# A change to a kernel

A Trainium2 kernel in Tile for eight cores. Each change is traced through the code before it is run; then its result is given, and at the end why.

## The inputs

From the reference program:

~~~python
kernel_name = 'mk_adaln_d1_jaxref_r4_e1bc7a'
_drawn_inputs = setup_float32
def setup_float32(seed: int=0):
    np.random.seed(seed)
    _w = jnp.asarray
    def _L0_attn_setup():
        import jax, jax.numpy as jnp
        import numpy as np
        B, S, HID = (4, 256, 256)
        H, D = (16, 64)
        NEG_INF = -10000000000.0
        def rope_alternate(inputs, position, min_timescale=1.0, max_timescale=10000.0):
            d = inputs.shape[-1]
            half = d // 2
            fraction = 2.0 * jnp.arange(half, dtype=jnp.float32) / d
            timescale = min_timescale * (max_timescale / min_timescale) ** fraction
            sinusoid = position[:, :, None, None] / timescale
            sin, cos = (jnp.sin(sinusoid), jnp.cos(sinusoid))
            first, second = jnp.split(inputs, 2, axis=-1)
            return jnp.concatenate([(first * cos - second * sin).astype(inputs.dtype), (second * cos + first * sin).astype(inputs.dtype)], axis=-1)
        key = jax.random.key(0)
        k1, k2, k3 = jax.random.split(key, 3)
        x = jax.random.normal(k1, (B, S, HID), dtype=jnp.float32)
        wqkv = jax.random.normal(k2, (HID, 3 * H * D), dtype=jnp.float32) * (1.0 / np.sqrt(HID))
        wo = jax.random.normal(k3, (H * D, HID), dtype=jnp.float32) * (1.0 / np.sqrt(H * D))
        return {'x': x, 'wqkv': wqkv, 'wo': wo}
    _L0_attn_in = _L0_attn_setup()
    def _L0_ffn_setup():
        import jax, jax.numpy as jnp
        import numpy as np
        NUM_EXPERTS = 8
        HIDDEN = 256
        FFN = 1024
        BATCH = 2
        SEQ = 512
        key = jax.random.key(0)
        k_x, k_g, k_u, k_d = jax.random.split(key, 4)
        scale_in = 1.0 / np.sqrt(HIDDEN)
        scale_mid = 1.0 / np.sqrt(FFN)
        return {'hidden_states': jax.random.normal(k_x, (BATCH, SEQ, HIDDEN), dtype=jnp.float32), 'Wg': jax.random.normal(k_g, (NUM_EXPERTS, HIDDEN, FFN), dtype=jnp.float32) * scale_in, 'Wu': jax.random.normal(k_u, (NUM_EXPERTS, HIDDEN, FFN), dtype=jnp.float32) * scale_in, 'Wd': jax.random.normal(k_d, (NUM_EXPERTS, FFN, HIDDEN), dtype=jnp.float32) * scale_mid}
    _L0_ffn_in = _L0_ffn_setup()
    _L0_c = _w((lambda *s: np.random.randn(*s).astype(np.float32) * 0.05)(8, 256))
    _L0_wmod = _w((lambda *s: np.random.randn(*s).astype(np.float32) * 0.05)(256, 6 * 256) * 256 ** (-0.5))
    _d = {'L0_attn_x': _L0_attn_in['x'], 'L0_attn_wqkv': _L0_attn_in['wqkv'], 'L0_attn_wo': _L0_attn_in['wo'], 'L0_ffn_Wg': _L0_ffn_in['Wg'], 'L0_ffn_Wu': _L0_ffn_in['Wu'], 'L0_ffn_Wd': _L0_ffn_in['Wd'], 'L0_c': _L0_c, 'L0_wmod': _L0_wmod}
    _x0 = _d['L0_attn_x']
    _d['L0_attn_x'] = jax.random.normal(jax.random.fold_in(jax.random.key(0), 1), (8, 512, 256), dtype=_x0.dtype)
    del _x0
    return _d
def setup_float32(seed=0):
    import zlib
    import numpy as np
    out = dict(_drawn_inputs(seed))
    spreads = {}
    factors = {}
    for name, (base, spread) in spreads.items():
        noise = np.random.default_rng([zlib.crc32(name.encode()), seed]).standard_normal(out[name].shape)
        drawn = base * np.exp(spread * noise) if base else spread * noise
        out[name] = jnp.asarray(drawn.astype(out[name].dtype))
    for name, factor in factors.items():
        out[name] = (out[name] * factor).astype(out[name].dtype)
    return out
def setup_inputs():
    return {k: jnp.asarray(v).astype(jnp.bfloat16) for k, v in setup_float32(0).items()}
~~~

## The kernel

This version passes the check below.

~~~python
import contextlib
import numpy as np
import ml_dtypes
import concourse.bass as bass
import concourse.tile as tile
from concourse import mybir
BF16 = mybir.dt.bfloat16
F32 = mybir.dt.float32
ALU = mybir.AluOpType
ACTF = mybir.ActivationFunctionType
P = 128
S = 512
NB = 4
HID = 256
KC = 2
H = 16
D = 64
FQ = H * D
E = 8
FFN = 1024
FT = FFN // P
EPS = 1e-5
def input_shard_spec():
    b = ("core_a", "core_b", "hbm")
    return {"L0_attn_x": (b, None, None), "L0_c": (b, None)}
def _rope_tables():
    half = D // 2
    fraction = 2.0 * np.arange(half, dtype=np.float64) / D
    timescale = 10000.0**fraction
    ang = np.arange(S, dtype=np.float64)[None, :] / timescale[:, None]
    cos, sin = np.cos(ang), np.sin(ang)
    ct = np.concatenate([cos] * 4, axis=0)
    st = np.concatenate([sin] * 4, axis=0)
    t = np.stack([ct, st, -st], axis=1).reshape(P, 3, 2, S // 2)
    return np.ascontiguousarray(t.transpose(0, 2, 1, 3)).reshape(P, 3 * S).astype(ml_dtypes.bfloat16)
class DstSplit:
    def __init__(self, parts):
        self.parts = parts
    def __getitem__(self, key):
        p, k, cols = key
        n = S // len(self.parts)
        a = cols.start // n
        return self.parts[a][p, k, cols.start - a * n : cols.stop - a * n]
def kernel(tc, ins, outs):
    nc = tc.nc
    x_d, wqkv_d, wo_d = ins["L0_attn_x"], ins["L0_attn_wqkv"], ins["L0_attn_wo"]
    wg_d, wu_d, wd_d = ins["L0_ffn_Wg"], ins["L0_ffn_Wu"], ins["L0_ffn_Wd"]
    c_d, wmod_d = ins["L0_c"], ins["L0_wmod"]
    out = outs[0]
    rope_d = nc.inline_tensor(_rope_tables(), name="rope_tables")
    with contextlib.ExitStack() as stack:
        stack.enter_context(tc.manual_schedule())
        cp = stack.enter_context(tc.sbuf_pool(name="const", bufs=1))
        ps = stack.enter_context(tc.psum_pool(name="ps", bufs=1))
        def bank(tag, shape, dtype, bufs=1):
            return ps.tile(shape, dtype, name=tag, tag=tag, bufs=bufs)
        x_sb = cp.tile([P, NB, HID], BF16, name="x_sb")
        c_sb = cp.tile([P, KC], BF16, name="c_sb")
        wmod_sb = cp.tile([P, KC, 6 * HID], BF16, name="wmod_sb", tag="W6")
        wqk_sb = cp.tile([P, KC, 2 * FQ], BF16, name="wqk_sb", tag="QK8")
        wv_sb = cp.tile([P, KC, FQ], BF16, name="wv_sb", tag="W4")
        rope_sb = cp.tile([P, 2, 3, S // 2], BF16, name="rope_sb")
        wo_sb = cp.tile([P, FT, HID], BF16, name="wo_sb")
        def load_x(eng, hb):
            eng.dma_start(out=x_sb[:, 2 * hb : 2 * hb + 2], in_=x_d[0, hb * 256 : (hb + 1) * 256].rearrange("(i p) d -> p i d", p=P))
        def load_wmod(eng, lo, hi):
            eng.dma_start(out=wmod_sb[:, :, lo:hi], in_=wmod_d[:, lo:hi].rearrange("(k p) f -> p k f", p=P))
        def load_wqkv(eng, lo, hi):
            dst = wqk_sb[:, :, lo:hi] if hi <= 2 * FQ else wv_sb[:, :, lo - 2 * FQ : hi - 2 * FQ]
            eng.dma_start(out=dst, in_=wqkv_d[:, lo:hi].rearrange("(k p) f -> p k f", p=P))
        def load_rope(a):
            nc.sync.dma_start(out=rope_sb[:, a], in_=rope_d[:, a * 3 * S // 2 : (a + 1) * 3 * S // 2].rearrange("p (t s) -> p t s", t=3))
        load_x(nc.sync, 0)
        nc.scalar.dma_start(out=c_sb[:], in_=c_d[0].rearrange("(k p) -> p k", p=P))
        load_wmod(nc.sync, 0, 512)
        load_wqkv(nc.sync, FQ, FQ + S)
        load_wqkv(nc.sync, 0, S)
        load_rope(0)
        load_x(nc.sync, 1)
        load_wqkv(nc.sync, FQ + S, 2 * FQ)
        load_wqkv(nc.sync, S, FQ)
        load_wqkv(nc.sync, 2 * FQ, 3 * FQ)
        load_wmod(nc.sync, 512, 1536)
        load_rope(1)
        nc.sync.dma_start(out=wo_sb[:], in_=wo_d.rearrange("(k p) f -> p k f", p=P))
        wg_sb = [cp.tile([P, KC, FFN], BF16, name=f"wg{e}") for e in range(E)]
        wu_sb = [cp.tile([P, KC, FFN], BF16, name=f"wu{e}") for e in range(E)]
        wd_sb = [cp.tile([P, FT, HID], BF16, name=f"wd{e}") for e in range(E)]
        def load_expert(e, what):
            dst, src = ((wg_sb, wg_d), (wu_sb, wu_d), (wd_sb, wd_d))[what]
            nc.sync.dma_start(out=dst[e][:], in_=src[e].rearrange("(k p) f -> p k f", p=P))
        for what in range(2):
            load_expert(0, what)
        wsrc = cp.tile([P, S], BF16, name="wsrc", tag="M1")
        def fill(tile_, n):
            for _ in range(n):
                nc.tensor.matmul(tile_[:], lhsT=wsrc[:, :P], rhs=wsrc[:, : tile_.shape[1]], start=True, stop=True)
        nc.vector.memset(wsrc[:], 0.0)
        ident = cp.tile([P, P], BF16, name="ident")
        nc.gpsimd.memset(ident[:], 0.0)
        nc.gpsimd.affine_select(out=ident[:], in_=ident[:], compare_op=ALU.not_equal, fill=1.0, base=0, pattern=[[-1, P]], channel_multiplier=1)
        mask = cp.tile([P, S], BF16, name="mask")
        nc.gpsimd.memset(mask[:], 0.0)
        nc.gpsimd.affine_select(out=mask[:, S - P : S], in_=mask[:, S - P : S], compare_op=ALU.is_ge, fill=-8e10, base=0, pattern=[[-1, P]], channel_multiplier=1)
        mhalf = cp.tile([P, NB], F32, name="mhalf")
        nc.gpsimd.memset(mhalf[:], -0.5)
        wk = stack.enter_context(tc.sbuf_pool(name="work", bufs=2))
        st = cp.tile([P, NB, 6], F32, name="st")
        mv = cp.tile([P, 2, NB, 2], F32, name="mv")
        rs = cp.tile([P, 2, NB], F32, name="rs")
        def layer_norm_T(src, blocks, dstT, which):
            layer_norm_stats(src, blocks, which)
            layer_norm_apply(src, blocks, dstT, which)
        def layer_norm_stats(src, blocks, which, later=False):
            b0, b1 = blocks[0], blocks[-1] + 1
            sbs = {b: wk.tile([P, 6], F32, name="bst", tag="bst") for b in blocks}
            for b in blocks:
                nc.vector.bn_stats(sbs[b][:], src[:, b, :])
            for b in blocks:
                nc.vector.bn_aggr(mv[:, which, b, :], sbs[b][:])
            nc.vector.tensor_scalar(rs[:, which, b0:b1], in0=mv[:, which, b0:b1, 1], scalar1=EPS, scalar2=None, op0=ALU.add)
            if later:
                return lambda: nc.gpsimd.tensor_tensor(rs[:, which, b0:b1], in0=rs[:, which, b0:b1], in1=mhalf[:, b0:b1], op=ALU.pow)
            nc.gpsimd.tensor_tensor(rs[:, which, b0:b1], in0=rs[:, which, b0:b1], in1=mhalf[:, b0:b1], op=ALU.pow)
        def layer_norm_xn(src, b, which):
            xn = wk.tile([P, HID], BF16, name="xn")
            nc.vector.tensor_scalar(xn[:], in0=src[:, b, :], scalar1=mv[:, which, b, 0:1], scalar2=rs[:, which, b : b + 1], op0=ALU.subtract, op1=ALU.mult)
            return xn
        def layer_norm_tr(xn, tag="mx", pad=0):
            if pad:
                fill(bank(tag, [P, S], F32, 2 if tag in "gu" else 1), pad)
            tp = bank(tag, [P, KC, P], BF16, 2 if tag in "gu" else 1)
            for k in range(KC):
                nc.tensor.transpose(tp[:, k, :], xn[:, k * P : (k + 1) * P], ident[:])
            return tp
        def layer_norm_x(src, b, which, tag="mx", pad=0):
            return layer_norm_tr(layer_norm_xn(src, b, which), tag, pad)
        def layer_norm_affine(tp, b, dstT, which, on_dve=False, split=False):
            for k in range(KC):
                if on_dve or (split and k == 1):
                    nc.vector.tensor_scalar(dstT[:, k, b * P : (b + 1) * P], in0=tp[:, k, :], scalar1=modT[which][:, 2 + k : 3 + k], scalar2=modT[which][:, k : k + 1], op0=ALU.mult, op1=ALU.add)
                    continue
                nc.scalar.activation(dstT[:, k, b * P : (b + 1) * P], tp[:, k, :], ACTF.Identity, scale=modT[which][:, 2 + k : 3 + k], bias=modT[which][:, k : k + 1])
        def layer_norm_apply(src, blocks, dstT, which, tag="mx"):
            for b in blocks:
                layer_norm_affine(layer_norm_x(src, b, which, tag), b, dstT, which)
        HS = S // 2
        qT = [cp.tile([P, H // 4, 2, HS], BF16, name=f"qT{a}", tag=f"qT{a}") for a in range(2)]
        kT = [cp.tile([P, H // 4, 2, HS], BF16, name=f"kT{a}") for a in range(2)]
        v_sb = [cp.tile([P, H, D + 1], BF16, name=f"v{b}", tag=f"v{b}") for b in range(NB)]
        for b in range(NB):
            nc.gpsimd.memset(v_sb[b][:, :, D : D + 1], 1.0)
        hT = [cp.tile([P, KC, HS], BF16, name=f"hT{a}") for a in range(2)]
        h2T = [cp.tile([P, KC, P], BF16, name=f"h2T{b}") for b in range(NB)]
        x1 = [cp.tile([P, HID], F32, name=f"x1{b}") for b in range(NB)]
        def qk_unit(a, which, tg, dve_add=False, tag="g"):
            dst, base = ((kT[a], FQ), (qT[a], 0))[which]
            A = bank(tag, [P, 2, HS], F32, 2)
            for s_ in range(2):
                c0 = base + (2 * tg + s_) * P
                for k in range(KC):
                    nc.tensor.matmul(A[:, s_, :], lhsT=wperm[:, k, c0 : c0 + P], rhs=hT[a][:, k, :], start=(k == 0), stop=(k == KC - 1))
            a_sb = wk.tile([P, 2, HS], BF16, name="a_sb", tag="hh", bufs=4)
            def evac():
                nc.scalar.copy(a_sb[:], A[:])
            def rope():
                t1 = wk.tile([P, 2, HS], BF16, name="t1", tag="s")
                t2 = wk.tile([P, 2, HS], BF16, name="t2", tag="u_sb")
                nc.vector.tensor_tensor(t1[:], in0=a_sb[:], in1=rope_sb[:, a, 0, :].unsqueeze(1).to_broadcast([P, 2, HS]), op=ALU.mult)
                nc.vector.tensor_tensor(t2[:], in0=a_sb[:], in1=rope_sb[:, a, 1:3, :], op=ALU.mult)
                (nc.vector if dve_add else nc.gpsimd).tensor_tensor(dst[:, tg, :, :], in0=t1[:], in1=t2[:, ::-1, :], op=ALU.add)
            return evac, rope
        def v_unit(b, hh, later=False, tag="g"):
            a = b // 2
            vp = bank(tag, [P, S], F32, 2)
            for k in range(KC):
                nc.tensor.matmul(vp[:], lhsT=hT[a][:, k, (b % 2) * P : (b % 2 + 1) * P], rhs=wv_sb[:, k, hh * S : (hh + 1) * S], start=(k == 0), stop=(k == KC - 1))
            def evac(eng=nc.scalar.copy):
                eng(v_sb[b][:, hh * 8 : (hh + 1) * 8, :D], vp[:].rearrange("p (h d) -> p h d", d=D))
            if later:
                return evac
            evac()
        by_head = {}
        def head_copy(name, src, lo, hi):
            if name not in by_head:
                if name == "q":
                    by_head[name] = cp.tile([P, H // 4, 2, HS], BF16, name="qR", tag="qT0")
                elif not by_head.get("kk"):
                    by_head["kk"] = cp.tile([P, 2, H // 4, 2, HS], BF16, name="kR", tag="QK8")
                    for a in range(2):
                        by_head[f"k{a}"] = by_head["kk"][:, a]
            dst = by_head[name]
            for j, s_ in order[lo:hi]:
                d0 = (j % 2) * 64 + s_ * 32
                (nc.sync.dma_start if name == "q" else nc.vector.tensor_copy)(out=dst[d0 : d0 + 32, :, j // 2, :], in_=src[j * 32 : j * 32 + 32, :, s_, :])
        order = [(j, s_) for j in range(4) for s_ in range(2)]
        GH = 4
        pads = {(0, 1): 1, (0, 3): 1}
        class Attn:
            def __init__(self, i, wide, late=99):
                self.i, self.W = i, (i + 1) * P
                self.done = 0
                self.wide, self.late = wide, late
                self.nmax = wk.tile([P, H], F32, name="nmax")
                self.rc = wk.tile([P, H], F32, name="rc")
                self.cx = wk.tile([P, H, D], BF16, name="cx", bufs=1)
                self.lgs, self.mls, self.pTs, self.cps, self.ctps = {}, {}, {}, {}, {}
            def mx(self, shape, dtype):
                return bank("acc" if self.wide and shape[1] == GH else "mx", shape, dtype)
            def lg(self, p):
                i, W = self.i, self.W
                if i == 0 and p in (1, 3):
                    banks = [bank(t, [P, S], F32) for t in ("mx", "acc")]
                elif i == 0 and p % 2:
                    banks = [bank("u", [P, S], F32, 2) for _ in range(2)]
                else:
                    banks = [bank(f"lg{o}", [P, S], F32) for o in range(2)]
                fill(banks[0], pads.get((i, p), 0))
                tg, j0 = p // 2, (p % 2) * 2
                if i >= 2:
                    for half in range(2):
                        c0, c1 = half * HS, min(W, (half + 1) * HS)
                        for o in range(2):
                            r0 = o * 64
                            nc.tensor.matmul(banks[o][:, c0:c1], lhsT=by_head["q"][r0 : r0 + 64, tg, p % 2, (i % 2) * P : (i % 2 + 1) * P], rhs=by_head[f"k{half}"][r0 : r0 + 64, tg, p % 2, : c1 - c0], start=True, stop=True, tile_position=(r0, 0))
                    self.lgs[p] = banks
                    return
                for half in range((i + 2) // 2):
                    c0, c1 = half * HS, min(W, (half + 1) * HS)
                    for s_ in range(2):
                        for o in range(2):
                            r0 = (j0 + o) * 32
                            nc.tensor.matmul(banks[o][:, c0:c1], lhsT=qT[i // 2][r0 : r0 + 32, tg, s_, (i % 2) * P : (i % 2 + 1) * P], rhs=kT[half][r0 : r0 + 32, tg, s_, : c1 - c0], start=(s_ == 0), stop=(s_ == 1), tile_position=(r0, 0))
                self.lgs[p] = banks
            def ttr(self, p):
                W = self.W
                if self.wide:
                    pair = wk.tile([P, 2, HS], F32, name="mlp", tag="ml")
                    tiles = [pair[:, o, :] for o in range(2)]
                else:
                    tiles = [wk.tile([P, S], F32, name="ml", tag="ml") for o in range(2)]
                for o, lg in enumerate(self.lgs.pop(p)):
                    h = 2 * p + o
                    nc.vector.tensor_tensor_reduce(out=tiles[o][:, :W], in0=lg[:, :W], in1=mask[:, S - W : S], scale=-0.125, scalar=3.0e38, op0=ALU.add, op1=ALU.min, accum_out=self.nmax[:, h : h + 1])
                    self.mls[h] = tiles[o]
            def ptr(self, g):
                tp = bank("u", [P, GH, P], BF16, 2)
                for j in range(GH):
                    nc.tensor.transpose(tp[:, j, :], self.prall[:, g * GH + j, :], ident[:])
                pT = wk.tile([P, GH, P], BF16, name="pT", tag="pT")
                nc.scalar.copy(pT[:], tp[:])
                self.pTs[g] = pT
            def ex(self, p, no_dma=False):
                i, W = self.i, self.W
                if p % 2 == 0:
                    if i > 0:
                        self.pr = wk.tile([P, GH, W], BF16, name="pr", tag="pr")
                    else:
                        if p == 0:
                            self.prall = wk.tile([P, H, W], BF16, name="prall", tag="pr")
                        self.pr = self.prall[:, 2 * p : 2 * p + GH, :]
                for o in range(2):
                    h = 2 * p + o
                    nc.scalar.activation(self.pr[:, h % GH, :], self.mls.pop(h)[:, :W], ACTF.Exp, scale=-1.0, bias=self.nmax[:, h : h + 1])
                if no_dma:
                    next_load(self, p)
                elif p % 2:
                    pT = wk.tile([P, GH * (i + 1), P], BF16, name="pT", tag="t" if self.i == 0 and p % 4 == 1 else "pT")
                    nc.sync.dma_start_transpose(pT[:], self.pr[:, :, :].rearrange("p g w -> p (g w)"))
                    next_load(self, p)
                    self.pTs[p // 2] = pT
            def pv(self, g, tag=None):
                i, pT = self.i, self.pTs.pop(g)
                cps = bank(tag, [P, GH, D + 1], F32, 2 if tag in "gu" else 1) if tag else self.mx([P, GH, D + 1], F32)
                for j in range(GH):
                    h = g * GH + j
                    for kb in range(i + 1):
                        nc.tensor.matmul(cps[:, j, :], lhsT=pT[:, j * (i + 1) + kb, :], rhs=v_sb[kb][:, h, :], start=(kb == 0), stop=(kb == i))
                self.cps[g] = cps
            def cxn(self, g):
                cps = self.cps.pop(g)
                sl = slice(g * GH, (g + 1) * GH)
                nc.vector.reciprocal(self.rc[:, sl], cps[:, :, D])
                nc.vector.tensor_tensor(self.cx[:, sl, :], in0=cps[:, :, :D], in1=self.rc[:, sl].unsqueeze(2).to_broadcast([P, GH, D]), op=ALU.mult)
            def ctp(self, g):
                cxf = self.cx[:].rearrange("p h d -> p (h d)")
                if self.wide and g == 3:
                    ctp = bank("acc", [P, 2, P], BF16)
                elif self.wide:
                    if g == 0:
                        self.ctall = bank("mx", [P, FT, P], BF16)
                    ctp = self.ctall[:, 2 * g : 2 * g + 2, :]
                else:
                    ctp = self.mx([P, 2, P], BF16)
                if g == 0:
                    self.cxT = wk.tile([P, FT, P], BF16, name="cxT", bufs=1)
                for k in range(2):
                    nc.tensor.transpose(ctp[:, k, :], cxf[:, (2 * g + k) * P : (2 * g + k + 1) * P], ident[:])
                self.ctps[g] = ctp
            def ctd(self, g):
                if g == 0:
                    self.cxT = wk.tile([P, FT, P], BF16, name="cxT", bufs=1)
                nc.sync.dma_start_transpose(self.cxT[:, 2 * g : 2 * g + 2, :], self.cx[:, g * GH : (g + 1) * GH, :].rearrange("p h d -> p (h d)"))
            def cte(self, g):
                nc.scalar.copy(self.cxT[:, 2 * g : 2 * g + 2], self.ctps.pop(g)[:, :2, :])
            def wo(self, ks=range(FT)):
                if self.done == 0:
                    self.wop = bank("u", [P, HID], F32, 2) if self.wide else bank("mx", [P, HID], F32)
                for k in ks:
                    nc.tensor.matmul(self.wop[:], lhsT=self.cxT[:, k, :], rhs=wo_sb[:, k, :], start=(self.done == 0), stop=(self.done == FT - 1))
                    self.done += 1
            def res(self):
                i, wop = self.i, self.wop
                tmp = wk.tile([P, HID], F32, name="tmp1", tag="tmp", bufs=1)
                nc.vector.tensor_tensor(tmp[:], in0=wop[:], in1=gates[:, 0, :], op=ALU.mult)
                nc.vector.scalar_tensor_tensor(x1[i][:], in0=tmp[:], scalar=4.0, in1=x_sb[:, i, :], op0=ALU.mult, op1=ALU.add)
                layer_norm_stats(X1(), [i], 1)
        class X1:
            def __getitem__(self, key):
                return x1[key[1]][:, :]
        LAG = 2
        class Ffn:
            def __init__(self, units):
                self.units = units
                self.hh, self.acc = {}, {}
                self.seen = {}
            def up(self, n):
                blk, e, f = self.units[n]
                g = bank("g", [P, 4, P], F32, 2)
                u = bank("u", [P, 4, P], F32, 2)
                for dstp, w in ((g, wg_sb[e]), (u, wu_sb[e])):
                    for j in range(4):
                        for k in range(KC):
                            nc.tensor.matmul(dstp[:, j, :], lhsT=w[:, k, (f + j) * P : (f + j + 1) * P], rhs=h2T[blk][:, k, :], start=(k == 0), stop=(k == KC - 1))
                self.g, self.u = g, u
                self.t = wk.tile([P, 4, P], F32, name="t")
                nc.scalar.activation(self.t[:], g[:], ACTF.Tanh, scale=0.5)
            def last(self, n):
                blk, e, f = self.units[n]
                gs = [bank("g", [P, 2, P], F32, 2), bank("lg1", [P, 2, P], F32)]
                us = [bank("u", [P, 2, P], F32, 2), bank("mx", [P, 2, P], F32)]
                for dsts, w in ((gs, wg_sb[e]), (us, wu_sb[e])):
                    for j in range(4):
                        for k in range(KC):
                            nc.tensor.matmul(dsts[j // 2][:, j % 2, :], lhsT=w[:, k, (f + j) * P : (f + j + 1) * P], rhs=h2T[blk][:, k, :], start=(k == 0), stop=(k == KC - 1))
                ts = [wk.tile([P, 2, P], F32, name="t_half", tag="t") for _ in range(2)]
                ss = [wk.tile([P, 2, P], BF16, name="s_half", tag="s") for _ in range(2)]
                hh = wk.tile([P, 4, P], BF16, name="hh", bufs=4)
                for h in range(2):
                    nc.scalar.activation(ts[h][:], gs[h][:], ACTF.Tanh, scale=0.5)
                for h in range(2):
                    nc.vector.scalar_tensor_tensor(ss[h][:], in0=ts[h][:], scalar=1.0, in1=gs[h][:], op0=ALU.add, op1=ALU.mult)
                for h in range(2):
                    nc.vector.tensor_tensor(hh[:, 2 * h : 2 * h + 2, :], in0=ss[h][:], in1=us[h][:], op=ALU.mult)
                self.hh[n] = hh
            def residual(self, b):
                rg = wk.tile([P, HID], F32, name="rg", tag="ml")
                y = wk.tile([P, HID], F32, name="y", tag="ml")
                hl = [wk.tile([P, HID], BF16, name=f"hl{q}", tag="xn") for q in range(2)]
                def mm():
                    for q in range(2):
                        nc.tensor.matmul(self.acc[b][:, b % 2, :], lhsT=ident[:], rhs=hl[q][:], start=False, stop=False, skip_group_check=True)
                return (
                    lambda: nc.vector.reciprocal(rg[:], gates[:, 1, :]),
                    lambda: nc.vector.scalar_tensor_tensor(y[:], in0=x1[b][:], scalar=0.5, in1=rg[:], op0=ALU.mult, op1=ALU.mult),
                    lambda: nc.vector.tensor_copy(hl[0][:], y[:]),
                    lambda: nc.vector.tensor_tensor(hl[1][:], in0=y[:], in1=hl[0][:], op=ALU.subtract),
                    mm,
                )
            def gate(self, n, mode):
                s = wk.tile([P, 4, P], BF16, name="s")
                hh = wk.tile([P, 4, P], BF16, name="hh", bufs=4)
                if mode != "psum":
                    u_sb = wk.tile([P, 4, P], BF16, name="u_sb")
                    nc.scalar.copy(u_sb[:], self.u[:])
                nc.vector.scalar_tensor_tensor(s[:], in0=self.t[:], scalar=1.0, in1=self.g[:], op0=ALU.add, op1=ALU.mult)
                if mode != "psum":
                    (nc.gpsimd if mode == "pool" else nc.vector).tensor_tensor(hh[:], in0=s[:], in1=u_sb[:], op=ALU.mult)
                else:
                    nc.vector.tensor_tensor(hh[:], in0=s[:], in1=self.u[:], op=ALU.mult)
                self.hh[n] = hh
            def down(self, n):
                if n < 0:
                    return
                blk, e, f = self.units[n]
                hh = self.hh.pop(n)
                a = (0, 0, 2, 3)[blk]
                first = a not in self.acc
                if first:
                    self.acc[a] = bank(("acc", None, "lg0", "acc")[a], [P, 2, HID], F32)
                self.seen[blk] = self.seen.get(blk, 0) + 1
                for j in range(4):
                    nc.tensor.matmul(self.acc[a][:, blk % 2, :], lhsT=hh[:, j, :], rhs=wd_sb[e][:, f + j, :], start=(first and j == 0), stop=(self.seen[blk] == 2 * E and j == 3), skip_group_check=True)
        mines = {}
        def finish_direct(acc, b):
            a = b // 2
            nc.vector.scalar_tensor_tensor(mines[a][:, b % 2, :], in0=acc[:, b % 2, :], scalar=2.0, in1=gates[:, 1, :], op0=ALU.mult, op1=ALU.mult)
        def finish_evac(acc, b, add):
            a = b // 2
            if a not in mines:
                mines[a] = cp.tile([P, 2, HID], BF16, name=f"mine{a}", tag=f"M{a}")
            tmp = wk.tile([P, HID], F32, name="tmp2", tag="tmp", bufs=1)
            nc.vector.scalar_tensor_tensor(tmp[:], in0=acc[:, b % 2, :], scalar=2.0, in1=gates[:, 1, :], op0=ALU.mult, op1=ALU.mult)
            add.tensor_tensor(mines[a][:, b % 2, :], in0=tmp[:], in1=x1[b][:], op=ALU.add)
        def finish_last(b, tag):
            mine = mines[b // 2][:, b % 2, :]
            every = cp.tile([P, 8, HID], BF16, name="every_last", tag=tag)
            with tc.collective(replica_groups=[list(range(8))], shared_outs=[every[:]], sems=2) as cc:
                parts = [slice(h * 64, (h + 1) * 64) for h in range(2)]
                incs = [cc.remote_dma_broadcast_einops(every[sl], mine[sl], remote_sem=cc.sems[h], repeat="R p f -> S p R f") for h, sl in enumerate(parts)]
                for h, sl in enumerate(parts):
                    cc.wait_inc(cc.sems[h], incs[h], acquire=[every[sl]])
            for h, sl in enumerate(parts):
                (nc.scalar if h else nc.sync).dma_start(out=out[:, b * P + h * 64 : b * P + (h + 1) * 64].rearrange("r p d -> p r d"), in_=every[sl])
        def finish_blocks(blocks, tag, last=False):
            nb = len(blocks)
            c0 = blocks[0] % 2
            mine = mines[blocks[0] // 2][:, c0 : c0 + nb, :]
            every = cp.tile([P, 8, nb * HID], BF16, name=f"every{blocks[0]}", tag=tag)
            with tc.collective(replica_groups=[list(range(8))], shared_outs=[every[:]], sems=1) as cc:
                (recv,) = cc.sems
                inc = cc.remote_dma_broadcast_einops(every[:], mine.rearrange("p b d -> p (b d)"), remote_sem=recv, repeat="R p f -> S p R f")
                cc.wait_inc(recv, inc, acquire=[every[:]])
            r0 = blocks[0] * P
            for q in range(2):
                for b in range(nb):
                    (nc.scalar if last and q else nc.sync).dma_start(out=out[q * 4 : q * 4 + 4, r0 + b * P : r0 + (b + 1) * P].rearrange("r p d -> p r d"), in_=every[:, q * 4 : q * 4 + 4, b * HID : (b + 1) * HID])
        warm = bank("acc", [P, S], F32)
        def warm_up(n, warm=warm):
            warm = warm or bank("g", [P, S], F32, 2)
            for _ in range(n):
                nc.tensor.matmul(warm[:], lhsT=wsrc[:, :P], rhs=wsrc[:], start=True, stop=True)
        warm_up(8)
        layer_norm_stats(x_sb, [0, 1], 0)
        sc = cp.tile([P, KC], BF16, name="sc")
        scb = cp.tile([P, 2, KC, P], BF16, name="scb", tag="M0")
        modT = [cp.tile([P, 4], F32, name=f"modT{j}") for j in range(2)]
        gates = cp.tile([P, 2, HID], F32, name="gates")
        if True:
            th = wk.tile([P, KC], F32, name="th", bufs=1)
            nc.scalar.activation(th[:], c_sb[:], ACTF.Tanh, scale=0.5)
            tw = wk.tile([P, KC], F32, name="tw", bufs=1)
            nc.vector.scalar_tensor_tensor(tw[:], in0=th[:], scalar=1.0, in1=c_sb[:], op0=ALU.add, op1=ALU.mult)
            nc.vector.tensor_scalar(sc[:], in0=tw[:], scalar1=0.5, scalar2=None, op0=ALU.mult)
            lo = wk.tile([P, KC], F32, name="lo", bufs=1)
            nc.vector.scalar_tensor_tensor(lo[:], in0=tw[:], scalar=0.5, in1=sc[:], op0=ALU.mult, op1=ALU.subtract)
            nc.vector.tensor_copy(scb[:, 0], sc[:].unsqueeze(2).to_broadcast([P, KC, P]))
            nc.vector.tensor_copy(scb[:, 1], lo[:].unsqueeze(2).to_broadcast([P, KC, P]))
        def mod_columns(j0, vecs, tag="mx"):
            mp = bank(tag, [P, 4], F32, 2 if tag in "gu" else 1)
            for j, vec in enumerate(vecs):
                for hh in range(KC):
                    for k in range(KC):
                        nc.tensor.matmul(mp[:, 2 * j + hh : 2 * j + hh + 1], lhsT=wmod_sb[:, k, vec * HID + hh * P : vec * HID + hh * P + P], rhs=sc[:, k : k + 1], start=(k == 0), stop=(k == KC - 1))
            m = modT[j0 // 4]
            nc.vector.tensor_copy(m[:, 0:2], mp[:, 0:2])
            nc.vector.tensor_scalar(m[:, 2:4], in0=mp[:, 2:4], scalar1=1.0, scalar2=None, op0=ALU.add)
        mod_columns(0, (0, 1))
        warm_up(2)
        tps = [layer_norm_x(x_sb, b, 0, f"lg{b}") for b in range(2)]
        warm_up(4)
        wperm = cp.tile([P, KC, 2 * FQ], BF16, name="wperm", tag="W8")
        def build_wperm(base, hf, eng):
            c0 = base + hf * S
            for k in range(KC):
                src = wqk_sb[:, k, c0 : c0 + S].rearrange("p (g j s c) -> p s g j c", g=2, j=4, s=2)
                dst = wperm[:, k, c0 : c0 + S].rearrange("p (g s j c) -> p s g j c", g=2, s=2, j=4)
                for s_ in range(2):
                    eng.tensor_copy(dst[:, s_], src[:, s_])
        def gate_mm(j, later=False):
            vec = (2, 5)[j]
            gp = bank("g", [P, HID], F32, 2)
            for q in range(2):
                for k in range(KC):
                    nc.tensor.matmul(gp[:], lhsT=scb[:, q, k, :], rhs=wmod_sb[:, k, vec * HID : (vec + 1) * HID], start=(q == 0 and k == 0), stop=(q == 1 and k == KC - 1))
            if later:
                return lambda: nc.scalar.copy(gates[:, j, :], gp[:])
            nc.scalar.copy(gates[:, j, :], gp[:])
        def gate_fix(j):
            g_ = gates[:, j, :]
            sg = wk.tile([P, HID], F32, name="sg", tag="tmp", bufs=1)
            nc.gpsimd.tensor_scalar(sg[:], in0=g_, scalar1=0.0, scalar2=0.5, op0=ALU.is_ge, op1=ALU.subtract)
            nc.gpsimd.tensor_tensor(g_, in0=sg[:], in1=g_, op=ALU.mult)
            nc.gpsimd.tensor_scalar(g_, in0=g_, scalar1=0.125, scalar2=None, op0=ALU.max)
            nc.gpsimd.tensor_tensor(g_, in0=g_, in1=sg[:], op=ALU.mult)
        loads = [(0, 2)] + [(e, w) for e in range(1, E) for w in range(3)]
        def slot_load():
            load_expert(*loads.pop(0))
        def next_load(at, p):
            n = 1 if at.i == 1 else 6 if at.i == 0 and p == 7 else 1 if at.i == 0 and p == 1 else 0
            for _ in range(n):
                if loads:
                    load_expert(*loads.pop(0))
        build_wperm(FQ, 0, nc.vector)
        build_wperm(0, 0, nc.gpsimd)
        build_wperm(FQ, 1, nc.gpsimd)
        for b in range(2):
            layer_norm_affine(tps[b], b, DstSplit(hT), 0, b == 1)
        K, Q = 0, 1
        pend = []
        def unit(a, which, tg, dve_add=False, tag="g"):
            evac, rope = qk_unit(a, which, tg, dve_add, tag)
            evac()
            pend.append(rope)
        def flush(n=1):
            for _ in range(n):
                if pend:
                    pend.pop(0)()
        at0, at1 = Attn(0, True), Attn(1, True, 4)
        ats = [(at0, p) for p in range(8)] + [(at1, p) for p in range(8)]
        def lg_idx(n):
            if n < 16:
                ats[n][0].lg(ats[n][1])
        unit(0, K, 0, True)
        unit(0, Q, 0, True, "u")
        layer_norm_stats(x_sb, [2, 3], 0)
        build_wperm(0, 1, nc.gpsimd)
        flush()
        unit(0, K, 1)
        flush()
        unit(0, Q, 1, False, "u")
        nm = wk.tile([P, 2], F32, name="nm", bufs=1)
        nc.vector.scalar_tensor_tensor(nm[:], in0=mv[:, 0, 2:4, 0], scalar=-1.0, in1=rs[:, 0, 2:4], op0=ALU.mult, op1=ALU.mult)
        def xn_dma(b):
            xb = wk.tile([P, HID], BF16, name="xn")
            nc.scalar.activation(xb[:], x_sb[:, b, :], ACTF.Identity, scale=rs[:, 0, b : b + 1], bias=nm[:, b - 2 : b - 1])
            nc.sync.dma_start_transpose(h2T[b][:], xb[:])
        fill(bank("mx", [P, S], F32), 4)
        v_unit(0, 0)
        xn_dma(3)
        lg_idx(0)
        flush()
        unit(0, K, 2)
        xn_dma(2)
        lg_idx(1)
        flush()
        unit(0, Q, 2, False, "u")
        at0.ttr(0)
        at0.ex(0)
        flush()
        unit(0, K, 3)
        at0.ttr(1)
        at0.ex(1)
        flush()
        lg_idx(2)
        unit(0, Q, 3, True, "u")
        lg_idx(3)
        at0.ttr(2)
        at0.ex(2)
        flush()
        v_unit(0, 1)
        ga = gate_mm(0, True)
        at0.ttr(3)
        ga()
        at0.ex(3)
        flush()
        lg_idx(4)
        lg_idx(5)
        v01 = v_unit(1, 0, True)
        at0.ttr(4)
        at0.ex(4)
        lg_idx(6)
        at0.ttr(5)
        at0.ex(5)
        lg_idx(7)
        at0.ttr(6)
        at0.pv(0)
        at0.ex(6)
        at0.ttr(7)
        at0.ex(7, True)
        v01()
        gate_fix(0)
        for b in (2, 3):
            for k in range(KC):
                nc.gpsimd.tensor_scalar(hT[1][:, k, (b - 2) * P : (b - 1) * P], in0=h2T[b][:, k, :], scalar1=modT[0][:, 2 + k : 3 + k], scalar2=modT[0][:, k : k + 1], op0=ALU.mult, op1=ALU.add)
        v10 = v_unit(1, 1, True)
        at0.cxn(0)
        lg_idx(8)
        at0.ptr(3)
        at1.ttr(0)
        at0.pv(1, "u")
        at0.ctp(0)
        at0.cxn(1)
        at0.cte(0)
        v10()
        at0.pv(3)
        at0.cxn(3)
        at0.pv(2, "u")
        at0.ctp(1)
        at0.cxn(2)
        at0.cte(1)
        at0.ctp(3)
        at0.cte(3)
        at0.wo(range(4))
        at0.ctp(2)
        at0.cte(2)
        at0.wo((6, 7))
        k0, k0_rope = qk_unit(1, K, 0)
        k0()
        at0.wo((4, 5))
        at1.ex(0)
        lg_idx(9)
        at0.res()
        mod_columns(4, (3, 4), "mx")
        k0_rope()
        unit(1, Q, 0, False, "u")
        v_unit(3, 0)
        unit(1, K, 1)
        unit(1, Q, 1, False, "u")
        v20 = v_unit(2, 0, True)
        xn0 = layer_norm_xn(X1(), 0, 1)
        tps0 = [bank(t, [P, P], BF16) for t in ("mx", "acc")]
        for k in range(KC):
            nc.tensor.transpose(tps0[k][:], xn0[:, k * P : (k + 1) * P], ident[:])
        nc.scalar.activation(h2T[0][:, 0, :], tps0[0][:], ACTF.Identity, scale=modT[1][:, 2:3], bias=modT[1][:, 0:1])
        nc.vector.tensor_scalar(h2T[0][:, 1, :], in0=tps0[1][:], scalar1=modT[1][:, 3:4], scalar2=modT[1][:, 1:2], op0=ALU.mult, op1=ALU.add)
        at1.ttr(1)
        v20()
        v_unit(2, 1, False, "u")
        flush(1)
        at0.wide = at1.wide = False
        at2, at3 = Attn(2, False), Attn(3, False)
        FS = [0, 4]
        units = [(b, e, f) for b in range(NB) for e in range(E) for f in FS]
        ffn = Ffn(units)
        NP = len(units)
        frontE, frontA, frontD, back, backL, backD, backT = {}, {}, {}, {}, {}, {}, {}
        def at_slot(d, n, *fns):
            d.setdefault(n, []).extend(fns)
        def pair(at, p, n):
            at_slot(backL, n, lambda: at.lg(p))
            at_slot(backT, n, lambda: at.ttr(p))
            at_slot(frontA, n + 1, lambda: at.ex(p))
        mx_used = set()
        def mx_slot(n):
            while n in mx_used:
                n += 1
            mx_used.add(n)
            return n
        def fin(at, g, n):
            n = mx_slot(n)
            at_slot(back, n, lambda: at.pv(g))
            at_slot(backD, n, lambda: at.cxn(g))
            if at.i > 1:
                at_slot(frontA, n + 1, lambda: at.ctd(g))
                return n + 2
            return fin2(at, g, n + (2 if at.i == 3 else 1))
        def fin2(at, g, n):
            n = mx_slot(n)
            at_slot(back, n, lambda: at.ctp(g))
            at_slot(frontE, n + 1, lambda: at.cte(g))
            return n + 1
        def ln_stage(i, n):
            st_ = {}
            at_slot(backD, n, lambda: st_.update(xn=layer_norm_xn(X1(), i, 1)))
            n = mx_slot(n + (2 if i == 3 else 1))
            at_slot(back, n, lambda: st_.update(tp=layer_norm_tr(st_["xn"])))
            at_slot(frontE, n + 1, lambda: layer_norm_affine(st_["tp"], i, DstSplit(h2T), 1))
        def close(at, i, n):
            n = mx_slot(n)
            at_slot(back, n, at.wo)
            at_slot(frontD, n + 1, at.res)
            ln_stage(i, n + 1)
        def qk(which, tg, n):
            d = {}
            at_slot(back, n, lambda: d.update(f=qk_unit(1, which, tg, False, "gu"[which])))
            at_slot(frontE, n + 1, lambda: d["f"][0]())
            at_slot(backT, n + 1, lambda: d["f"][1]())
        def vu(b, hh, n):
            d = {}
            at_slot(back, n, lambda: d.update(f=v_unit(b, hh, True, "gu"[hh])))
            at_slot(frontE, n + 1, lambda: d["f"]())
        for n in range(11):
            at_slot(frontA, n, slot_load)
        for p in range(2, 8):
            pair(at1, p, p - 2)
        fin(at1, 0, 3)
        fin(at1, 1, 5)
        fin(at1, 2, 8)
        close(at1, 1, fin(at1, 3, 10))
        s2 = [16, 17, 18, 19, 20, 21, 22, 23]
        s3 = [24, 25, 26, 27, 29, 30, 32, 33]
        def copies(name, src, plan):
            lo = 0
            for n, m in plan:
                at_slot(backT, n, lambda lo=lo, m=m: head_copy(name, src, lo, lo + m))
                lo += m
        copies("k0", kT[0], ((4, 1), (5, 1), (6, 1), (7, 1), (8, 1), (9, 1), (10, 2)))
        copies("k1", kT[1], ((11, 2), (12, 2), (14, 2), (15, 2)))
        copies("q", qT[1], ((13, 4), (14, 4)))
        at_slot(frontA, 0, lambda: at1.ex(1))
        for n in range(1, 4):
            at_slot(frontD, n, flush)
        for m, n in enumerate((5, 7, 8, 9)):
            qk(m % 2, 2 + m // 2, n)
        vu(3, 1, 13)
        for at, sl in ((at2, s2), (at3, s3)):
            for p in range(8):
                pair(at, p, sl[p])
            for g in range(4):
                n = fin(at, g, sl[2 * g + 1] + at.i + 1)
            close(at, at.i, n)
        at_slot(back, 36, lambda: gate_mm(1), lambda: gate_fix(1))
        at_slot(frontD, 44, lambda: finish_evac(ffn.acc[0], 0, nc.gpsimd))
        at_slot(frontD, 45, lambda: finish_evac(ffn.acc[0], 1, nc.gpsimd))
        at_slot(back, 46, lambda: finish_blocks([0, 1], "W8"))
        *steps, fold = ffn.residual(3)
        for n, fn in enumerate(steps):
            at_slot(backD, 54 + n, fn)
        at_slot(back, 60, fold)
        at_slot(frontD, 51, lambda: finish_evac(ffn.acc[2], 2, nc.gpsimd))
        at_slot(back, 52, lambda: finish_blocks([2], "W6"))
        for n in range(NP):
            for fn in frontE.pop(n, []):
                fn()
            if n < NP - 1:
                ffn.up(n)
            else:
                ffn.last(n)
            for fn in frontA.pop(n, []):
                fn()
            for fn in frontD.pop(n, []):
                fn()
            if n < NP - 1:
                ffn.gate(n, "dve" if n >= 36 else "psum" if n > 7 and n % 4 == 3 else "pool")
            ffn.down(n - LAG)
            for d in (back, backL, backD, backT):
                for fn in d.pop(n, []):
                    fn()
        assert not back and not backL and not backD and not backT and not frontE and not frontA and not frontD and not back
        for n in range(NP - LAG, NP):
            ffn.down(n)
        finish_direct(ffn.acc[3], 3)
        finish_last(3, "W4")
~~~

## The check

Each version is built for the chip and then run in the instruction-level simulator with its race detector on. The run must end, and the outputs must be finite and agree with the reference within bounds. A version can fail by a data race, a semaphore race, a deadlock, NaN or inf, wrong values, a read of memory that it has not written, or a refusal by the build. The simulator fills memory that was never written with NaN and refuses most reads of bytes that still belong to an earlier tile. Tile gives a tile its slot at its first write; tiles of one tag take their slots in the order in which the code first writes them, while other ready work may be reordered; a deadlock over slots is found when the kernel is built. The race detector takes semaphore waits and drains, with what follows from them, as order. Queue order serves between TensorE's matmuls and transposes, except in the row-tile case below; on another engine it does not order a compute instruction's write after an earlier compute instruction's read, whatever the distance. It also counts as data races, when nothing orders them, two engines on one PSUM bank and 32-partition quadrant, reads included; two matmuls from different row tiles of one tiling mode into one bank and quadrant; and two Pool instructions in which different Q7 cores both read or both write the same 16 partitions, the cores being counted from each operand's start partition. A wait on an engine's compute instruction covers its earlier compute instructions. Most reads of SBUF or PSUM bytes last written under another tensor's name are refused, padding included.

## Change 1, to the kernel above

~~~diff
--- before.py
+++ after.py
@@ -679,7 +679,7 @@
         fin(at1, 2, 8)
         close(at1, 1, fin(at1, 3, 10))
         s2 = [16, 17, 18, 19, 20, 21, 22, 23]
-        s3 = [24, 25, 26, 27, 29, 30, 32, 33]
+        s3 = [24, 25, 26, 27, 29, 30, 32, 34]
         def copies(name, src, plan):
             lo = 0
             for n, m in plan:
~~~

### Trace

1. The diff has one hunk. `s3[7]` goes from 33 to 34. It feeds `pair(at3, 7, sl[7])` and, through `sl[2 * g + 1]` with g=3, `fin(at3, 3, ...)` and `close(at3, 3, n)`. Touched, among others: PSUM tags `lg0`, `lg1`, `mx`; work tags `ml`, `pr`, `pT`, `cxT`, `tmp`, `xn`; `h2T[3]`. No shape or operand changes.

2. New slots of the pair. `at_slot(backL, n, lambda: at.lg(p))` puts `lg(7)` at 34, `ttr(7)` in `backT` 34 and `ex(7)` in `frontA` 35. Before the change these were 33, 33 and 34.

3. New slots of the tail. For at3, g=0: 25+4=29; g=1: 27+4=31; g=2: 30+4=34; g=3: 34+4=38 (was 37). at2 holds mx slots 20, 22, 24, 26, 28 and 30, so 38 is free. `pv(3)` and `cxn(3)` come at 38, `ctd(3)` at `frontA` 39, and `fin` returns 40. `close` puts `wo` at 40, `res` at `frontD` 41, `xn` at `backD` 41, the transpose at mx slot 43 and the affine at `frontE` 44.

4. Is `h2T[3]` late for its reader? Units number 16 per block, so block 3 begins at unit 48. The affine at 44 is traced before `up(48)`. This closes. `ex(7)` at 35 also precedes `pv(3)` at 38, and every slot is below 64, so the final assert on empty dicts holds.

5. Does another `mx` or `pT` user collide? `pv(2)` stays at mx slot 34 and pops `pTs[2]`, made by `ex(5)` at 31. `pTs[3]` is made by `ex(7)` at 35. Each is popped once; this closes by `self.pTs[p // 2] = pT`.

6. Who else uses `lg0` near slot 34? `lg` for i=3 takes `banks = [bank(f"lg{o}", [P, S], F32) for o in range(2)]`, with bufs=1. In `down`, `self.acc[a] = bank(("acc", None, "lg0", "acc")[a], [P, 2, HID], F32)`. For a=2 this is `lg0`, also one buffer. Unit 32 is block 2, e=0, f=0, so a=2 and `first` is true there.

7. When is `down(32)` traced? `ffn.down(n - LAG)` with LAG=2 reaches it at n=34. In the loop body it stands before `for d in (back, backL, backD, backT)`. At slot 34 the order is therefore: `down(32)` first writes `acc[2]` in `lg0`, then `lg(7)` asks for `lg0`. `pads.get((3, 7), 0)` is 0, so the first write of the new tile is the logits matmul itself, still after `down(32)`.

8. In the old schedule, `lg(7)` at 33 wrote `lg0`, `ttr(7)` at 33 read it, and `down(32)` at 34 took the slot after that release. Slot 33 was the last one before the accumulator. Now the order of first writes is swapped.

9. When does `acc[2]` release `lg0`? Its accumulation runs through `down(47)` at slot 49, and its reader is `finish_evac(ffn.acc[2], 2, ...)` in `frontD` 51. So `lg(7)` at 34 must wait for work traced at 49 and 51. `tc.manual_schedule()` makes TensorE issue its instructions in traced order; there, `down(33)` to `down(47)` stand behind the blocked `lg(7)`, which is a cycle.

10. Could reordering of ready work escape it, with block 2's downs going ahead of `lg(7)`? By data alone they could, since the downs need only `h2T[2]` and experts; the traced order that `tc.manual_schedule()` keeps on TensorE forbids it. The evacuation, besides, writes `tmp = wk.tile([P, HID], F32, name="tmp2", tag="tmp", bufs=1)`. `res` of at3, traced at 41, writes `tmp1` under that same one-slot tag, and tag order puts it before the `tmp2` of slot 51. `res` reads `wop`, which needs `cxT`, `ctd(3)`, `cxn(3)`, `pv(3)`, `ex(7)`, `ttr(7)` and `lg(7)`. `lg(7)` needs the `lg0` slot that only the evacuation frees. The cycle closes again, independent of queue order.

11. Would `lg1` offer a way out? Both banks are needed by `ttr(7)`, since it loops over `self.lgs.pop(p)`; `lg1` being free does not help.

12. Weighing. The slot cycle on `lg0` holds on every schedule: `acc[2]` owns the only buffer and cannot be read out until at3's last pair has finished, while that pair waits for the buffer. No earlier fault appears in the shifted tail. A deadlock over slots is found when the kernel is built, so the forecast is a deadlock.

Verdict before the run: it deadlocks (chance of passing: 3 in 100).

### Result

The version deadlocked.

~~~text
concourse.bass_interp.DeadlockException: Deadlock detected!
Tile lg0_2348 (needed by I-2350, InstMatmult from kernel.py::225) is waiting for a slot of tag 'lg0' (without tag= or offset=, a tile's tag is its name) of pool 'ps' (bufs=1); all of that tag's slots are held by lg0_2326.
If the tiles on a line above must be live at the same time, raise bufs= for their tag or give some of them another tag.
Core 0, ins I-2351, InstMatmult from kernel.py::225 deadlocked waiting for instruction I-2350, InstMatmult from kernel.py::225 to start in instruction I-2351
Core 0, ins I-2352, InstMatmult from kernel.py::225 deadlocked waiting for instruction I-2351, InstMatmult from kernel.py::225 to start in instruction I-2352
Core 0, ins I-2358, InstCustomDveAnt from kernel.py::244 deadlocked waiting for instruction I-2350, InstMatmult from kernel.py::225 to complete in instruction I-2358
Core 0, ins I-2358, InstCustomDveAnt from kernel.py::244 deadlocked waiting for instruction I-2352, InstMatmult from kernel.py::225 to complete in instruction I-2358
Core 0, ins I-2359, InstCustomDveAnt from kernel.py::244 deadlocked waiting for instruction I-23
~~~

## Trying a fix

Steps 6 to 10 found it: `lg0_2326` is `acc[2]`, first written by `down(32)`; `lg0_2348` is the logits bank of `lg(7)`, whose matmul I-2350 waits with `bufs=1`. The repair writes and reads that pair before `down(32)` within slot 34.

~~~diff
--- before.py
+++ after.py
@@ -629,6 +629,7 @@
             d.setdefault(n, []).extend(fns)
         def pair(at, p, n):
-            at_slot(backL, n, lambda: at.lg(p))
-            at_slot(backT, n, lambda: at.ttr(p))
+            early = n == 4 * E + LAG
+            at_slot(frontA if early else backL, n, lambda: at.lg(p))
+            at_slot(frontD if early else backT, n, lambda: at.ttr(p))
             at_slot(frontA, n + 1, lambda: at.ex(p))
         mx_used = set()
~~~

4 * 8 + 2 is 34, so only `s3[7]` moves. `lg(7)` and `ttr(7)` now precede `down(32)`, which takes `lg0` after that read; `ttr(7)` also precedes `cxn(2)`, so Vector order forms no cycle with `pv(2)`. `ex(6)` at 33 has already read the two `ml` tiles. `ex(7)` and `ctd(2)` share slot 35, in an acyclic order. The tail still ends at 44, before `up(48)`. A hidden race in that tail is the remaining, small risk. Chance of passing: 92 in 100.

The patched version passed the check.

The pass confirms that `lg(7)` and `ttr(7)` ahead of `down(32)` in slot 34 free `lg0` in time, and that the shifted tail hid no fault the check reports; the patched version was not run on a chip. The patch cures the fault for the check and keeps `s3[7]` at 34, with `ex(7)` at 35. It gives up the pair's place behind `gate(34)` and `down(32)`. Both moves were run together. The code alone shows that `ttr(7)` cannot move without `lg(7)`, since `self.lgs.pop(p)` would find no entry; the run does not test `lg(7)` moved alone.

## Why change 1 failed

The rule comes from the check's description and from the message's line on slots: with bufs=1, a new `lg0` tile waits until the holder's last reader is done, and first writes of one tag keep code order. Before the change `lg(7)` and `ttr(7)` stood at slot 33, so they had finished with `lg0` in traced order before `down(32)` asked for it.

On a chip. The build stops while the instructions are being ordered, so no program exists and nothing reaches a chip.

The trace in hindsight. Steps 6 to 9 decided it and hold: one `lg0` buffer, `down(32)` ahead of `lg(7)` in slot 34, release only after 49 and 51. On the question of step 10, whether the downs could run ahead, the message gives a sign but no proof: I-2351 waits only for I-2350 to start, so TensorE kept its order there, but no down is named. The `tmp` chain of step 10 agrees with the code, though the printed part of the message does not show it. The patched version kept the whole shifted tail and passed, which bears out steps 3 to 5: the shift itself did no harm, only the order within slot 34.

To carry over. When a change moves a step in a slot table, recount the order of first writes on each tag it touches, in SBUF or PSUM, within a slot and across slots. Where a tile must wait because all the tag's buffers are held, ask whether the last use of the tile that must free one depends on the blocked step, through data, through another tag or through the order of an engine's queue.
